# A change to a kernel

A Trainium2 kernel in Tile. Each change is traced through the code before it is run; then its result is given, and at the end why.

## The inputs

From the reference program:

~~~python
kernel_name = 'mk_hybrid_d4_jaxref_r8_8521d3'
~~~

The reference program's inputs, by name, type and shape:

~~~text
L0_attn_a_X: float32 [8, 512, 128]
L0_attn_a_Wq: float32 [128, 128]
L0_attn_a_Wv: float32 [128, 128]
L0_attn_a_q_norm_w: float32 [16, 8]
L0_attn_a_v_norm_w: float32 [16, 8]
L0_attn_b_Wq: float32 [128, 128]
L0_attn_b_Wk: float32 [128, 128]
L0_attn_b_Wv: float32 [128, 128]
L0_ffn_gate_w: float32 [8, 128]
L0_ffn_expert_bias: float32 [8]
L0_ffn_w_up: float32 [8, 512, 128]
L0_ffn_w_down: float32 [8, 128, 512]
L1_attn_a_Wqkv: float32 [128, 384]
L1_attn_a_bqkv: float32 [384]
L1_attn_a_Wout: float32 [128, 128]
L1_attn_a_bout: float32 [128]
L1_attn_b_Wk: float32 [128, 128]
L1_attn_b_Wq: float32 [128, 128]
L1_attn_b_Wv: float32 [128, 128]
L1_ffn_Wg: float32 [128, 8]
L1_ffn_bg: float32 [8]
L1_ffn_W1: float32 [8, 128, 512]
L1_ffn_b1: float32 [8, 512]
L1_ffn_W2: float32 [8, 512, 128]
L1_ffn_b2: float32 [8, 128]
L2_attn_a_Wq: float32 [128, 128]
L2_attn_a_bq: float32 [128]
L2_attn_a_Wk: float32 [128, 128]
L2_attn_a_bk: float32 [128]
L2_attn_a_Wv: float32 [128, 128]
L2_attn_a_bv: float32 [128]
L2_attn_a_Wo: float32 [128, 128]
L2_attn_a_bo: float32 [128]
L2_attn_b_w_qkv: float32 [128, 384]
L2_attn_b_w_proj: float32 [128, 128]
L2_attn_b_b_proj: float32 [128]
L2_attn_b_ln_gamma: float32 [128]
L2_attn_b_ln_beta: float32 [128]
L2_ffn_w_gate: float32 [352, 128]
L2_ffn_w_up: float32 [352, 128]
L2_ffn_w_down: float32 [128, 352]
L3_attn_a_qkv_w: float32 [384, 128]
L3_attn_a_qkv_b: float32 [384]
L3_attn_a_proj_w: float32 [128, 128]
L3_attn_a_proj_b: float32 [128]
L3_attn_b_w_norm_in: float32 [128]
L3_attn_b_w_norm_out: float32 [128]
L3_attn_b_router_w1: float32 [128, 64]
L3_attn_b_router_w2: float32 [64, 3]
L3_attn_b_router_b2: float32 [3]
L3_attn_b_ttt_w1: float32 [128, 32]
L3_attn_b_ttt_b1: float32 [32]
L3_attn_b_ttt_w2: float32 [32, 32]
L3_attn_b_ttt_b2: float32 [32]
L3_attn_b_lambdas: float32 [8]
L3_attn_b_slr_wq1: float32 [128, 32]
L3_attn_b_slr_wq2: float32 [128, 32]
L3_attn_b_slr_wk1: float32 [128, 32]
L3_attn_b_slr_wk2: float32 [128, 32]
L3_attn_b_slr_wv: float32 [128, 32]
L3_attn_b_slr_wo: float32 [32, 128]
L3_attn_b_slr_lam: float32 []
L3_attn_b_landmarks: float32 [64, 128]
L3_attn_b_mix_w: float32 [256, 128]
L3_attn_b_bus_compress: float32 [128, 128]
L3_attn_b_bus_expand: float32 [128, 128]
L3_attn_b_bus_publish: float32 [128, 128]
L3_ffn_w_gate: float32 [352, 128]
L3_ffn_w_up: float32 [352, 128]
L3_ffn_w_down: float32 [128, 352]
~~~

## The kernel

This version passes the check below. Parts that the changes do not touch are left out, as marked.

~~~python
from contextlib import ExitStack
import numpy as np
import concourse.bass as bass
import concourse.tile as tile
from concourse import mybir
from concourse.masks import make_identity
from concourse._compat import with_exitstack
F32 = mybir.dt.float32
BF16 = mybir.dt.bfloat16
I32 = mybir.dt.int32
AF = mybir.ActivationFunctionType
ALU = mybir.AluOpType
AX = mybir.AxisListType
P = 128
B, S, D, H, HD = 8, 512, 128, 16, 8
NT = S // P
EXPERTS, HID = 8, 512
FF = 352
CH = [(0, 128), (128, 128), (256, 96)]
# ... lines 20 to 27 stand in the diff
N_CONST = C_ROW1 + 1
def _constants():
    c = np.zeros((P, N_CONST), np.float32)
    p, f = np.arange(P)[:, None], np.arange(P)[None, :]
    c[:, C_MASK + 384 : C_MASK + 512] = np.where(f <= p, 0.0, NEG)
    c[:, C_LIN : C_LIN + P] = p <= f
    c[:, C_BD : C_BD + P] = p // HD == f // HD
    inv = (1.0 / np.float32(10000.0) ** (np.arange(0, HD, 2, dtype=np.float32) / HD)).astype(np.float32)
    ang = np.arange(S, dtype=np.float32)[:, None] * inv[None, :]
# ... lines 37 to 46 stand in the diff
    c[:, C_SINB : C_SINB + B * HD] = sin[:B].reshape(-1)
    c[:, C_PRIO : C_PRIO + EXPERTS] = np.arange(EXPERTS, 0, -1)
    c[:, C_IOTA : C_IOTA + P] = f
    c[:, C_STEP : C_STEP + B * NT] = P * np.arange(B * NT)
    c[:, C_ROW1] = np.arange(P) + 1
    return c
def bc(ap, axis, n):
    ap = ap.unsqueeze(axis)
    shape = list(ap.shape)
    shape[axis] = n
    return ap.to_broadcast(shape)
class Net:
    def __init__(self, ctx, tc, a):
# ... lines 60 to 63 left out
        self.aw = ctx.enter_context(tc.tile_pool(name="aw", bufs=2))
# ... lines 65 to 75 left out
        for b in range(1, B):
            nc.sync.dma_start(self.xb(b), xd[:, b * NT : (b + 1) * NT, :])
        self.ident = g.tile([P, P], F32, name="ident")
        make_identity(nc, self.ident)
        self.identbf = g.tile([P, P], BF16, name="identbf")
        nc.vector.tensor_copy(self.identbf, self.ident)
# ... lines 82 to 88 stand in the diff
        self.least = g.tile([P, 2], F32, name="least")
        nc.gpsimd.memset(self.least[:, 0:1], 1e-12)
# ... lines 91 to 98 stand in the diff
        return self.xn[:, b * NT : (b + 1) * NT, :]
    def xTb(self, b):
        return self.xT[:, b * S : (b + 1) * S]
    def cc(self, at, n):
        return self.c[:, at : at + n]
    def sc(self):
        return self.p_sc.tile([P, 2, 512], F32, tag="sc", name="sc")
    def av(self):
        return self.bank("av")
    def m(self):
        return self.bank("m")
    def bank(self, name):
        return self.p_b.tile([P, 512], F32, tag="bank", name=name)
    def small(self, shape, tag):
# ... lines 113 to 119 stand in the diff
        src = self.a[key]
        t = self.aw.tile([P, 768], F32, tag="rows", name=key)
        self.nc.scalar.dma_start(t[:, : src.shape[1]], src.partition_broadcast(P))
        return t
    def add_x(self, b, what):
        self.nc.vector.tensor_tensor(self.xb(b), self.xb(b), what, ALU.add)
# ... lines 126 to 133 left out
    def stats(self, src, eps):
        nc = self.nc
        st = self.small([P, NT, 6], "bnst")
        mv = self.small([P, NT, 2], "bnmv")
# ... lines 138 to 143 left out
    def norm(self, out, src, eps=LN_EPS):
        mv, rs = self.stats(src, eps)
        for t in range(NT):
            self.nc.vector.tensor_scalar(
                out[:, t, :], src[:, t, :], mv[:, t, 0:1], rs[:, t : t + 1], ALU.subtract, ALU.mult
            )
    def transposed(self, out, src, act=False):
        nc = self.nc
        pt = self.m()
        for t in range(NT):
            nc.tensor.transpose(pt[:, t * P : (t + 1) * P], src[:, t, :], self.ident)
        if act:
            nc.scalar.copy(out, pt)
        else:
            nc.vector.tensor_copy(out, pt)
# ... lines 159 to 172 left out
    def linear_attention(self):
        nc = self.nc
        w = self.weights("l0a_w")
        with self.tc.tile_pool(name="l0a", bufs=2) as pool, self.tc.tile_pool(
            name="l0a_fix", bufs=1
        ) as fix, self.tc.manual_schedule():
# ... lines 179 to 208 left out
                        box["ss"] = pool.tile([P, P], F32, tag="ss", name="ss")
# ... lines 210 to 267 left out
            def chunk_steps(b, box):
# ... lines 269 to 310 left out
                def weigh(t):
                    tok = slice(t * P, (t + 1) * P)
# ... lines 313 to 335 left out
                def copy():
                    box["oT"] = pool.tile([P, S], F32, tag="oT", name="oT")
                    nc.scalar.activation(box["oT"], box["o"], AF.Copy, scale=cols[:, 1:2])
                def finish():
                    pt = self.m()
                    for t in range(NT):
                        tok = slice(t * P, (t + 1) * P)
                        nc.tensor.transpose(pt[:, tok], box["oT"][:, tok], self.ident)
                    self.add_x(b, pt.rearrange("p (t d) -> p t d", t=NT))
                steps = [lambda: scores(0), lambda: carry(0)]
# ... lines 346 to 354 left out
            for b in range(B):
                main, finish = chunk_steps(b, box)
                sides = []
                if tail is not None:
                    sides.append((0.2, [tail]))
                if b + 1 < B:
                    box = {}
                    sides.append((1.0, begin_steps(b + 1, box)))
                self.together(main, *sides)
                tail = finish
            tail()
# ... lines 366 to 373 stand in the diff
    def moe_load(self, key):
        nc, a = self.nc, self.a
        w1 = self.moe_pool.tile([P, EXPERTS * self.W1], F32, tag="w1", name=f"{key}_w1")
        w2 = self.moe_pool.tile([P, EXPERTS * HID], F32, tag="w2", name=f"{key}_w2")
        for w, name in ((w1, f"{key}_w1"), (w2, f"{key}_w2")):
            n = w.shape[1]
            for q in range(4):
                cols = slice(q * n // 4, (q + 1) * n // 4)
# ... lines 382 to 387 left out
    def first_max(self, pool, w, one, tag):
# ... lines 389 to 392 left out
        key = pool.tile([P, n, EXPERTS], F32, tag="key", name="key")
# ... lines 394 to 399 left out
    def moe(self, ws, first):
# ... lines 401 to 403 left out
        N = B * NT
        KT = K * N
        TILES = KT + EXPERTS - 1
        with self.tc.tile_pool(name="moe", bufs=2) as pool, self.tc.tile_pool(
            name="moe_fix", bufs=1
        ) as fix, self.tc.tile_pool(name="moe_dram", bufs=1, space=bass.MemoryType.DRAM) as dram:
            xd = dram.tile([N * P, D], F32, tag="xd", name="xd")
            yd = dram.tile([TILES * P, D], F32, tag="yd", name="yd")
            def f(shape, tag, dt=F32):
                return fix.tile(shape, dt, tag=tag, name=tag)
# ... lines 414 to 479 left out
            tiles = f([P, EXPERTS], "tiles")
# ... lines 481 to 539 left out
                def weights(i):
                    e = nc.vector.value_load(
                        ei[0:1, 0, i : i + 1], min_val=0, max_val=(EXPERTS - 1) * self.W1
                    )
                    w1c[i] = pool.tile([P, self.W1], F32, tag="w1c", name="w1c", bufs=3)
                    nc.vector.tensor_copy(w1c[i], w1[:, bass.ds(e, self.W1)])
# ... lines 546 to 601 left out
            for b in range(B):
# ... lines 603 to 611 left out
                if first:
                    o = pool.tile([P, NT, D], F32, tag="o", name="o")
                    for t in range(NT):
                        j = b * NT + t
                        nc.scalar.activation(o[:, t, :], got[0][:, t, :], AF.Copy, scale=share[:, j : j + 1])
                        nc.vector.scalar_tensor_tensor(
                            o[:, t, :], got[1][:, t, :], share[:, N + j : N + j + 1], o[:, t, :], ALU.mult, ALU.add
                        )
                    self.norm(o, o)
                    nc.vector.tensor_tensor(o, o, self.xnb(b), ALU.add)
# ... lines 622 to 627 stand in the diff
    )
    FULL = (
# ... lines 630 to 636 stand in the diff
        def begin():
            box["nm"] = pool.tile([P, NT, 16], F32, tag="nm", name="nm")
            if causal:
                box["pm"] = pool.tile([P, 16, 10], F32, tag="pm", name="pm")
        def unit(g, jp, u):
            ss = [self.bank("mx") for _ in range(2)]
            if causal:
                for s in ss:
                    if len(units[u]) == 2:
                        out, mask = s[:, 256:512], self.maskbf
                    else:
# ... lines 648 to 661 stand in the diff
                    )
            for k, s in enumerate(ss):
                h = 4 * g + 2 * jp + k
                if causal:
                    at = (0, 4, 8)[u]
                    n = sum(x[1] for x in units[u])
                    nc.vector.tensor_reduce(
                        box["pm"][:, h, at : at + n // P],
# ... lines 670 to 675 left out
        def end():
            if causal:
                for t, at, n in ((3, 0, 4), (2, 4, 3), (0, 7, 1), (1, 8, 2)):
                    nc.vector.tensor_reduce(
                        box["nm"][:, t, :], box["pm"][:, :, at : at + n], AX.X, ALU.max, negate=True
                    )
        def place():
# ... lines 683 to 711 stand in the diff
            wide = sum(x[2] for x in units[u])
            e = pool.tile([P, 2, S], F32, tag="e", name="e", bufs=bufs)
            nc.scalar.activation(e[:, :, 0:wide], s[:, :, 0:wide], AF.Exp, scale=scale)
            if causal:
                for _, _, _, col in units[u]:
                    nc.gpsimd.affine_select(
                        out=e[:, :, col : col + P],
                        in_=e[:, :, col : col + P],
# ... lines 720 to 725 left out
            return e
        def weigh(g, u, es):
            if u == 0:
# ... lines 729 to 737 stand in the diff
                        skip_group_check=True,
                    )
        def copy(g):
            acc[g, "T"] = pool.tile([P, S], F32, tag="avT", name="avT", bufs=1)
            nc.scalar.copy(acc[g, "T"], acc[g])
        def turn(g):
            pt = self.bank("m")
            for t in range(NT):
                tok = slice(t * P, (t + 1) * P)
                nc.tensor.transpose(pt[:, tok], acc[g, "T"][:, tok], self.ident)
            done(g, pt.rearrange("p (t j c) -> p t j c", t=NT, j=4))
        es = {}
        def first(g, u):
# ... lines 751 to 764 left out
        def rest():
            while late:
                late.pop(0)()
        steps = []
# ... lines 769 to 780 left out
    def mha(self, key, rope, biases, eps=None, post=None):
        nc, a = self.nc, self.a
        w = self.weights(f"{key}_w")
        rows = self.rows(f"{key}_rows")
        if biases:
            cols = self.aw.tile([P, 4], F32, tag="cols", name=f"{key}_cols")
# ... lines 787 to 819 stand in the diff
                    if rope:
                        nc.vector.scalar_tensor_tensor(
                            nat, ps, cols[:, 2 * which : 2 * which + 1], self.cc(C_COS, S), ALU.add, ALU.mult
                        )
# ... lines 824 to 830 stand in the diff
                        nc.tensor.matmul(pr, lhsT=w[:, at + P : at + 2 * P], rhs=xT, start=True, stop=True)
                        rot = pool.tile([P, S], F32, tag="rot", name="rot")
                        nc.vector.scalar_tensor_tensor(
# ... lines 834 to 842 stand in the diff
                    at = (4 if rope else 2) * P
                    for t in range(NT):
                        nc.tensor.matmul(
                            pv[:, t * P : (t + 1) * P],
                            lhsT=xT[:, t * P : (t + 1) * P],
                            rhs=w[:, at : at + P],
                            start=True,
# ... lines 850 to 882 stand in the diff
                        box["attn"] = pool.tile([P, NT, D], F32, tag="attn", name="attn")
                    den = self.one_over(o, eps)
                    nc.vector.tensor_tensor(
                        box["attn"][:, :, 32 * g : 32 * g + 32].rearrange("p t (j d) -> p t j d", j=4),
                        o[:, :, :, 0:HD],
                        bc(den, 3, HD),
                        ALU.mult,
                    )
                def finish():
                    at = (5 if rope else 3) * P
                    o = self.project(pool, box["attn"], w[:, at : at + P], key)
                    out = pool.tile([P, NT, D], F32, tag="attn", name="out")
                    nc.vector.tensor_tensor(out, o, bc(rows[:, P : 2 * P], 1, NT), ALU.add)
# ... lines 896 to 905 stand in the diff
                sides = []
                if tail is not None:
# ... lines 908 to 915 stand in the diff
    def post_norm(self, pool, b, out, rows):
        nc = self.nc
        nc.gpsimd.tensor_tensor(out, out, self.xnb(b), ALU.add)
        y = pool.tile([P, NT, D], F32, tag="attnT", name="y")
        self.norm(y, out)
        nc.vector.tensor_tensor(y, y, bc(rows[:, 2 * P : 3 * P], 1, NT), ALU.mult)
        nc.vector.tensor_tensor(y, y, bc(rows[:, 3 * P : 4 * P], 1, NT), ALU.add)
# ... lines 923 to 1004 stand in the diff
                    nc.gpsimd.tensor_tensor(y, y, self.xnb(b), ALU.add)
                    st = self.small([P, 6], "b_st")
                    mv = self.small([P, 2], "b_mv")
# ... lines 1008 to 1041 stand in the diff
    def batch_attention(self):
        nc = self.nc
        w = self.weights("l1a_w")
        rows = self.rows("l1a_rows")
        n = NT * D
        with self.tc.tile_pool(name="l1a", bufs=1) as fix, self.tc.tile_pool(name="l1a_p", bufs=2) as pool:
            qk = fix.tile([P, 2, B, n], F32, tag="qk", name="qk")
            v = fix.tile([P, B, n], F32, tag="v", name="v")
            sc = fix.tile([P, B, NT * H, B], F32, tag="scores", name="scores")
            nc.gpsimd.memset(sc, NEG)
            for b in range(B):
                self.ln(b)
                for t in range(NT):
                    ps = self.sc()
                    tok = self.xTb(b)[:, t * P : (t + 1) * P]
# ... lines 1057 to 1102 left out
            for k in range(B):
                for i in range(k, B, 4):
                    m = min(4, B - i)
                    vv = v[:, i - k : i - k + m].rearrange("p i (h d) -> p (i h) d", d=HD)
                    wt = bc(sc[:, i : i + m, :, k].rearrange("p i h -> p (i h)"), 2, HD)
# ... lines 1108 to 1124 left out
        scale = D**-0.5
        with self.tc.tile_pool(name="l1b", bufs=2) as pool:
# ... lines 1127 to 1174 left out
        box = {}
        def tile(name, w):
            return pool.tile([P, w], F32, tag=f"{tag}_{name}", name=f"{tag}_{name}")
# ... lines 1178 to 1212 left out
        with self.tc.tile_pool(name=f"{key}_raw", bufs=1) as pool, self.tc.manual_schedule():
# ... lines 1214 to 1233 left out
        with self.tc.tile_pool(name="fp4", bufs=1) as pool, self.tc.manual_schedule():
# ... lines 1235 to 1240 left out
            def norm(b):
                rs, shift = norms.pop(b)
                for t in range(NT):
                    nc.scalar.activation(
                        self.xnb(b)[:, t, :],
                        self.xb(b)[:, t, :],
                        AF.Identity,
                        bias=shift[:, t : t + 1],
                        scale=rs[:, t : t + 1],
                    )
                xq[b] = self.quantize_steps(pool, self.xnb(b).rearrange("p t d -> p (t d)"), NT * D, "qx")
# ... lines 1252 to 1319 left out
    def hybrid(self):
        nc, a = self.nc, self.a
        w = self.weights("l3b_w")
        rows = self.rows("l3b_rows")
        wq, wk, wv, r1 = w[:, 0:64], w[:, 64:128], w[:, 128:160], w[:, 160:224]
# ... lines 1325 to 1327 left out
        wo, land, r2 = w[0:32, 929:1057], w[0:64, 1057:1185], w[0:64, 1185:1188]
        with self.tc.tile_pool(name="l3b", bufs=1) as fix, self.tc.tile_pool(name="l3b_p", bufs=2) as pool:
# ... lines 1330 to 1379 left out
            spread = fix.tile([B, 2, B], F32, tag="spread", name="spread")
# ... lines 1381 to 1404 left out
            for b in range(B):
# ... lines 1406 to 1485 left out
                col = self.small([P, 1], "bus")
# ... lines 1487 to 1489 left out
                col = self.small([P, 1], "bus")
# ... lines 1491 to 1493 left out
                col = self.small([P, 1], "bus")
# ... lines 1495 to 1501 left out
    def run(self, out, first=0, upto=16):
# ... lines 1503 to 1522 left out
        with self.tc.tile_pool(name="moe_w", bufs=1) as self.moe_pool:
# ... lines 1524 to 1527 left out
        with self.tc.tile_pool(name="ffn_w", bufs=1) as self.ffn_pool:
# ... lines 1529 to 1538 left out
def _packed(i):
    f = {k: np.asarray(v) for k, v in i.items()}
    swap = np.arange(D) ^ 1
    def cat(*parts):
        return np.concatenate([np.asarray(p) for p in parts], axis=1)
    def row(*parts):
        return np.concatenate([np.asarray(p).reshape(-1) for p in parts])[None, :]
    def low(p):
        out = np.zeros((P, p.shape[1]), np.float32)
        out[: p.shape[0]] = p
        return out
# ... lines 1550 to 1563 stand in the diff
    d["moe0_w1"] = first_weights(f["L0_ffn_w_up"].transpose(0, 2, 1), np.zeros((EXPERTS, HID), np.float32))
    d["moe0_w2"] = f["L0_ffn_w_down"].reshape(EXPERTS, D, 4, P).transpose(3, 0, 2, 1).reshape(P, -1)
    d["moe0_small"] = f["L0_ffn_gate_w"].T
    d["moe0_row"] = row(f["L0_ffn_expert_bias"])
    d["moe1_w1"] = first_weights(f["L1_ffn_W1"], f["L1_ffn_b1"])
    d["moe1_w2"] = f["L1_ffn_W2"].reshape(EXPERTS, 4, P, D).transpose(2, 0, 1, 3).reshape(P, -1)
    d["moe1_small"] = f["L1_ffn_Wg"]
    d["moe1_row"] = row(f["L1_ffn_bg"])
    d["moe1_b2"] = row(f["L1_ffn_b2"])
    w, bq = f["L1_attn_a_Wqkv"], f["L1_attn_a_bqkv"]
# ... lines 1574 to 1582 stand in the diff
    rope_layer(
# ... lines 1584 to 1590 stand in the diff
        gate, up, down = (f[f"{name}_ffn_w_{part}"] for part in ("gate", "up", "down"))
        pad = np.zeros((2, 3 * P, D), np.float32)
        pad[0, :FF], pad[1, :FF] = gate, up
        d[f"{key}_w"] = cat(pad.reshape(6, P, D).transpose(1, 0, 2).reshape(P, -1), down)
    h = {k[len("L3_attn_b_") :]: v for k, v in f.items() if k.startswith("L3_attn_b_")}
    d["l3b_w"] = cat(
        h["slr_wq1"], h["slr_wq2"], h["slr_wk1"], h["slr_wk2"], h["slr_wv"], h["router_w1"],
        h["mix_w"][:D], h["mix_w"][D:], h["bus_compress"], h["bus_publish"], h["bus_expand"],
# ... lines 1599 to 1603 left out
def kernel(**inputs):
# ... lines 1605 to 1608 left out
    for name, a in _packed(inputs).items():
        arrays[f"in_{name}"] = a
        args[name] = nc.dram_tensor(f"in_{name}", a.shape, mybir.dt.from_np(a.dtype), kind="ExternalInput").ap()
# ... lines 1612 to 1616 left out
~~~

## The check

Each version is built for the chip and then run in the instruction-level simulator with its race detector on. The run must end, and the outputs must be finite and agree with the reference within bounds. A version can fail by a data race, a semaphore race, a deadlock, NaN or inf, wrong values, a read of memory that it has not written, or a refusal by the build. The simulator fills memory that was never written with NaN and refuses most reads of bytes that still belong to an earlier tile. Tile gives a tile its slot at its first write; tiles of one tag take their slots in the order in which the code first writes them, while other ready work may be reordered; a deadlock over slots is found when the kernel is built. The race detector takes semaphore waits and drains, with what follows from them, as order. Queue order serves between TensorE's matmuls and transposes, except in the row-tile case below; on another engine it does not order a compute instruction's write after an earlier compute instruction's read, whatever the distance. It also counts as data races, when nothing orders them, two engines on one PSUM bank and 32-partition quadrant, reads included; two matmuls from different row tiles of one tiling mode into one bank and quadrant; and two Pool instructions in which different Q7 cores both read or both write the same 16 partitions, the cores being counted from each operand's start partition. A wait on an engine's compute instruction covers its earlier compute instructions. Most reads of SBUF or PSUM bytes last written under another tensor's name are refused, padding included.

## Change 1, to the kernel above

~~~diff
--- before.py
+++ after.py
@@ -20,8 +20,8 @@
 NEG = -1e30
 LN_EPS = 1e-5
 SIXTH_UP = float(np.nextafter(np.float32(1.0 / 6.0), np.float32(1.0)))
-C_MASK, C_LIN, C_BD, C_COS, C_SIN, C_ONE1, C_ONE8, C_RSEL, C_COSB, C_SINB, C_PRIO = (
-    0, 512, 640, 768, 1280, 1792, 1793, 1794, 1798, 1862, 1926
+C_MASK, C_LIN, C_BD, C_COS, C_SIN, C_RSEL, C_COSB, C_SINB, C_PRIO = (
+    0, 512, 640, 768, 1280, 1792, 1796, 1860, 1924
 )
 C_IOTA = C_PRIO + EXPERTS
 C_STEP, C_ROW1 = C_IOTA + 128, C_IOTA + 160
@@ -37,10 +37,8 @@
     cos = np.repeat(np.cos(ang), 2, axis=1).astype(np.float32)
     sin = np.repeat(np.sin(ang), 2, axis=1).astype(np.float32)
     sin[:, 0::2] *= -1.0
-    c[:, C_COS : C_COS + S] = np.tile(cos.T, (H, 1))
-    c[:, C_SIN : C_SIN + S] = np.tile(sin.T, (H, 1))
-    c[:, C_ONE1] = np.arange(P) % 32 == 1
-    c[:, C_ONE8] = np.arange(P) % 32 == 8
+    c[:, C_COS : C_COS + S] = np.repeat(cos.T, H, axis=0)
+    c[:, C_SIN : C_SIN + S] = np.repeat(sin.T, H, axis=0)
     for r in range(4):
         c[:, C_RSEL + r] = np.arange(P) % 32 // HD == r
     c[:, C_COSB : C_COSB + B * HD] = cos[:B].reshape(-1)
@@ -82,7 +80,7 @@
         self.maskbf = g.tile([P, 2 * P], BF16, name="maskbf")
         for k in range(2):
             nc.vector.tensor_copy(self.maskbf[:, k * P : (k + 1) * P], self.cc(C_MASK + 384, P))
-        self.mhalf = g.tile([P, P], F32, name="mhalf")
+        self.mhalf = g.tile([P, NT], F32, name="mhalf")
         nc.gpsimd.memset(self.mhalf, -0.5)
         self.ones = g.tile([P, P], F32, name="ones")
         nc.gpsimd.memset(self.ones, 1.0)
@@ -91,8 +89,6 @@
         nc.gpsimd.memset(self.least[:, 1:2], -1e-12)
         self.half = g.tile([P, 1], I32, name="half")
         nc.gpsimd.memset(self.half, 0x00400000)
-        self.inv128 = g.tile([P, P], F32, name="inv128")
-        nc.gpsimd.memset(self.inv128, 1.0 / P)
     def xb(self, b):
         return self.x[:, b * NT : (b + 1) * NT, :]
     def xnb(self, b):
@@ -113,7 +109,7 @@
         return self.sm.tile(shape, F32, tag=tag, name=tag)
     def weights(self, key):
         src = self.a[key]
-        t = self.aw.tile([P, 1536], F32, tag="aw", name=key)
+        t = self.aw.tile([P, 1188], F32, tag="aw", name=key)
         self.nc.sync.dma_start(t[:, : src.shape[1]], src)
         return t
     def rows(self, key):
@@ -366,8 +362,9 @@
     @staticmethod
     def together(main, *sides):
         at = [((i + 1) / len(main), 0, f) for i, f in enumerate(main)]
-        for k, (share, side) in enumerate(sides):
-            at += [((i + 0.5) / len(side) * share, k + 1, f) for i, f in enumerate(side)]
+        for k, (to, side, *rest) in enumerate(sides):
+            begin = rest[0] if rest else 0
+            at += [((i + 0.5) / len(side) * (to - begin) + begin, k + 1, f) for i, f in enumerate(side)]
         for _, _, f in sorted(at, key=lambda x: x[:2]):
             f()
     W1 = HID + 4
@@ -622,6 +619,7 @@
                     self.add_x(b, o)
                 else:
                     self.add_x(b, got[0])
+    ROWS, DEEP = 72, 74
     CAUSAL = (
         (((0, 0, 512, 0),), ((1, 128, 384, 0), (3, 384, 128, 384)), ((2, 256, 256, 0),)),
         (((3, 512, 0),), ((2, 384, 0), (0, 128, 384)), ((1, 256, 0),)),
@@ -630,7 +628,44 @@
         tuple(((t, 0, 512, 0),) for t in range(4)),
         tuple(((t, 512, 0),) for t in range(4)),
     )
-    def max_steps(self, pool, qbf, kbf, qpad, causal):
+    VW = 9 * H + 24
+    def thirds_tiles(self, pool):
+        nc = self.nc
+        sets = []
+        for i in range(2):
+            qs = [pool.tile([self.DEEP, 2048], BF16, tag=f"q{i}{g}", name=f"q{i}{g}") for g in range(4)]
+            ks = [pool.tile([self.DEEP, 2048], BF16, tag=f"k{i}{g}", name=f"k{i}{g}") for g in range(4)]
+            for k in ks:
+                nc.gpsimd.memset(k, 1.0)
+            sets.append((qs, ks))
+        return sets
+    def value_tiles(self, pool, n):
+        tiles = []
+        for i in range(n):
+            v = pool.tile([P, NT, self.VW], F32, tag=f"vaug{i}", name=f"vaug{i}")
+            self.nc.gpsimd.memset(v, 1.0)
+            tiles.append(v)
+        return tiles
+    def thirds(self, pool, x, bufs=None):
+        nc = self.nc
+        t = pool.tile([P, 3, S], BF16, tag="thirds", name="thirds")
+        r = pool.tile([P, S], F32, tag="rot", name="left", bufs=bufs)
+        nc.scalar.copy(t[:, 0, :], x)
+        nc.gpsimd.tensor_tensor(r, x, t[:, 0, :], ALU.subtract)
+        nc.scalar.copy(t[:, 1, :], r)
+        nc.gpsimd.tensor_tensor(t[:, 2, :], r, t[:, 1, :], ALU.subtract)
+        return t
+    def load_thirds(self, tile, d, g, which):
+        v = d[:, g * 2048 : (g + 1) * 2048]
+        if which == 0:
+            src = bass.AP(tensor=v.tensor, offset=v.offset, ap=[[0, 3]] + [list(k) for k in v.ap])
+            self.nc.sync.dma_start(tile[0 : self.ROWS, :], src)
+            return
+        for r in range(3):
+            u = v[8 * r : 8 * r + 8]
+            src = bass.AP(tensor=u.tensor, offset=u.offset, ap=[[0, 3]] + [list(k) for k in u.ap])
+            self.nc.sync.dma_start(tile[24 * r : 24 * r + 24, :], src)
+    def max_steps(self, pool, dram, qs, ks, head, causal):
         nc = self.nc
         units = (self.CAUSAL if causal else self.FULL)[1]
         box = {}
@@ -648,14 +683,13 @@
                         n = units[u][0][1]
                         out, mask = s[:, n - P : n], self.maskbf[:, 0:P]
                     nc.tensor.matmul(out, lhsT=self.identbf, rhs=mask, start=True, stop=False, skip_group_check=True)
-            for t, n, col in units[u]:
-                for k, s in enumerate(ss):
-                    j = 2 * jp + k
-                    rows = slice(32 * j, 32 * j + 32)
+            for k, s in enumerate(ss):
+                q, key = (head(x[g][0 : self.ROWS], 2 * jp + k) for x in (qs, ks))
+                for t, n, col in units[u]:
                     nc.tensor.matmul(
                         s[:, col : col + n],
-                        lhsT=qbf[rows, g, t * P : (t + 1) * P],
-                        rhs=kbf[rows, g, 0:n],
+                        lhsT=q[:, t, :],
+                        rhs=key[:, 0 : n // P, :],
                         start=not causal,
                         stop=True,
                         skip_group_check=True,
@@ -683,29 +717,39 @@
             pt = self.bank("m")
             for t in range(NT):
                 nc.tensor.transpose(pt[0:16, t * P : (t + 1) * P], box["nm"][:, t, :], self.ident)
-            mT = pool.tile([16, S], F32, tag="mT", name="mT")
-            nc.vector.tensor_copy(mT, pt[0:16, :])
+            mT = pool.tile([16, 2, S], BF16, tag="mT", name="mT", bufs=1)
+            nc.vector.tensor_copy(mT[:, 0, :], pt[0:16, :])
+            nc.vector.tensor_tensor(mT[:, 1, :], pt[0:16, :], mT[:, 0, :], ALU.subtract)
+            d = dram.tile([2, 16 * S], BF16, tag="shift", name="shift")
+            nc.sync.dma_start(d.rearrange("r (h n) -> h r n", h=16), mT)
             for g in range(4):
-                nc.sync.dma_start(qpad[1:P:32, g, :], mT[4 * g : 4 * g + 4, :])
+                dst = qs[g][self.ROWS : self.DEEP]
+                if causal:
+                    nc.sync.dma_start(dst, d[:, g * 2048 : (g + 1) * 2048])
+                else:
+                    for r in range(2):
+                        nc.sync.dma_start(
+                            dst[r : r + 1],
+                            d[r, g * 2048 : (g + 1) * 2048].rearrange("(q t n) -> t q n", q=4, t=4),
+                        )
         steps = [begin]
         for g in range(4):
             for u in range(len(units)):
                 steps += [lambda g=g, jp=jp, u=u: unit(g, jp, u) for jp in range(2)]
         return steps + [end, place]
-    def exp_steps(self, pool, qpad, kpad, vaug, scale, causal, done, bufs):
+    def exp_steps(self, pool, qs, ks, head, vaug, scale, causal, done, bufs):
         nc = self.nc
         units = (self.CAUSAL if causal else self.FULL)[0]
         acc, late = {}, []
         def scores(g, jp, u):
             s = self.sc()
-            for t, at, n, col in units[u]:
-                for jj in range(2):
-                    j = 2 * jp + jj
-                    rows = slice(32 * j, 32 * j + 32)
+            for jj in range(2):
+                q, key = (head(x[g], 2 * jp + jj) for x in (qs, ks))
+                for t, at, n, col in units[u]:
                     nc.tensor.matmul(
                         s[:, jj, col : col + n],
-                        lhsT=kpad[rows, g, t * P : (t + 1) * P],
-                        rhs=qpad[rows, g, at : at + n],
+                        lhsT=key[:, t, :],
+                        rhs=q[:, at // P : (at + n) // P, :],
                         start=True,
                         stop=True,
                     )
@@ -729,9 +773,10 @@
                 acc[g] = self.bank("av")
             for t, at, n, col in units[u]:
                 for j in range(4):
+                    first = 9 * (4 * g + j)
                     nc.tensor.matmul(
                         acc[g][32 * j : 32 * j + 32, at : at + n],
-                        lhsT=vaug[:, t, 4 * g + j, :],
+                        lhsT=vaug[:, t, first : first + 32],
                         rhs=es[j // 2][:, j % 2, col : col + n],
                         start=u == 0,
                         stop=u == len(units) - 1,
@@ -787,33 +832,19 @@
             nc.scalar.dma_start(cols, a[f"{key}_cols"])
         with self.tc.tile_pool(name=f"{key}_fix", bufs=1) as fix, self.tc.tile_pool(
             name=f"{key}_p", bufs=2
-        ) as pool, self.tc.manual_schedule():
-            pads, bfs, vaugs = [], [], []
-            for i in range(2):
-                qpad = fix.tile([P, 4, S], F32, tag=f"qpad{i}", name=f"qpad{i}")
-                kpad = fix.tile([P, 4, S], F32, tag=f"kpad{i}", name=f"kpad{i}")
-                qbf = fix.tile([P, 4, S], BF16, tag=f"qbf{i}", name=f"qbf{i}")
-                kbf = fix.tile([P, 4, S], BF16, tag=f"kbf{i}", name=f"kbf{i}")
-                nc.gpsimd.memset(qbf, 0.0)
-                nc.gpsimd.memset(kbf, 0.0)
-                nc.gpsimd.memset(qpad, 0.0)
-                nc.vector.memset(kpad, 0.0)
-                nc.vector.tensor_scalar(kpad, kpad, self.cc(C_ONE1, 1), None, ALU.add)
-                pads.append((qpad, kpad))
-                bfs.append((qbf, kbf))
-            for i in range(3):
-                vaug = fix.tile([P, NT, H, 32], F32, tag=f"vaug{i}", name=f"vaug{i}")
-                nc.gpsimd.memset(vaug, 1.0)
-                vaugs.append(vaug)
-            nats = {}
-            def spread(dst, src):
-                for g in range(4):
-                    nc.sync.dma_start(dst[0:P:4, g, :], src[32 * g : 32 * g + 32, :])
+        ) as pool, self.tc.tile_pool(
+            name=f"{key}_d", bufs=2, space=bass.MemoryType.DRAM
+        ) as dram, self.tc.manual_schedule():
+            sets = self.thirds_tiles(fix)
+            vaugs = self.value_tiles(fix, 3)
+            stored = {}
+            def head(t, j):
+                return t[:, j * S : (j + 1) * S].rearrange("p (t n) -> p t n", t=NT)
             def project_steps(b):
                 xT = self.xTb(b)
+                nats = {}
                 def one(which):
-                    nat = pool.tile([P, S], F32, tag=f"nat{which}", name=f"nat{which}")
-                    nats[b, which] = nat
+                    nat = nats[which] = pool.tile([P, S], F32, tag="nat", name="nat")
                     ps = self.bank("m")
                     at = which * 2 * P if rope else which * P
                     nc.tensor.matmul(ps, lhsT=w[:, at : at + P], rhs=xT, start=True, stop=True)
@@ -824,7 +855,7 @@
                     else:
                         nc.scalar.copy(nat, ps)
                 def two(which):
-                    nat = nats[b, which]
+                    nat = nats[which]
                     if rope:
                         at = which * 2 * P
                         pr = self.bank("m")
@@ -834,9 +865,10 @@
                             rot, pr, cols[:, 2 * which + 1 : 2 * which + 2], self.cc(C_SIN, S), ALU.add, ALU.mult
                         )
                         nc.gpsimd.tensor_tensor(nat, nat, rot, ALU.add)
-                    natbf = pool.tile([P, S], BF16, tag="natbf", name="natbf")
-                    nc.gpsimd.tensor_copy(natbf, nat)
-                    spread(bfs[b % 2][which], natbf)
+                def store(which):
+                    d = stored[b, which] = dram.tile([24, 16 * S], BF16, tag=f"d{which}", name=f"d{which}")
+                    t = self.thirds(pool, nats[which])
+                    nc.sync.dma_start(d.rearrange("(a d) (h n) -> (d h) a n", a=3, h=16), t)
                 def values():
                     vaug = vaugs[b % 3]
                     pv = self.bank("m")
@@ -850,33 +882,32 @@
                             stop=True,
                         )
                     pv = pv.rearrange("p (t h d) -> p t h d", t=NT, h=H)
+                    to = vaug[:, :, 0 : 9 * H].rearrange("p t (h d) -> p t h d", h=H)[:, :, :, 0:HD]
                     if biases:
                         nc.vector.tensor_tensor(
-                            vaug[:, :, :, 0:HD],
-                            pv,
-                            bc(rows[:, 0:P].rearrange("p (h d) -> p h d", h=H), 1, NT),
-                            ALU.add,
+                            to, pv, bc(rows[:, 0:P].rearrange("p (h d) -> p h d", h=H), 1, NT), ALU.add
                         )
                     else:
-                        nc.scalar.copy(vaug[:, :, :, 0:HD], pv)
+                        nc.scalar.copy(to, pv)
                 return [
                     lambda: self.norm(self.xnb(b), self.xb(b)),
                     lambda: self.transposed(xT, self.xnb(b), act=True),
                     lambda: one(0),
                     lambda: two(0),
                     lambda: one(1),
+                    lambda: store(0),
                     lambda: two(1),
                     values,
+                    lambda: store(1),
                 ]
+            def load_steps(b):
+                def load(g):
+                    for which in range(2):
+                        self.load_thirds(sets[b % 2][which][g], stored[b, which], g, which)
+                return [lambda g=g: load(g) for g in range(4)]
             def shift_steps(b):
-                qpad, kpad = pads[b % 2]
-                qbf, kbf = bfs[b % 2]
-                def begin():
-                    spread(qpad, nats.pop((b, 0)))
-                    spread(kpad, nats.pop((b, 1)))
-                return [begin] + self.max_steps(pool, qbf, kbf, qpad, True)
+                return self.max_steps(pool, dram, *sets[b % 2], head, True)
             def attend_steps(b):
-                qpad, kpad = pads[b % 2]
                 box = {}
                 def done(g, o):
                     if g == 0:
@@ -896,10 +927,11 @@
                     if post is not None:
                         out = post(pool, b, out, rows)
                     nc.gpsimd.tensor_tensor(self.xb(b), self.xb(b), out, ALU.add)
-                return self.exp_steps(pool, qpad, kpad, vaugs[b % 3], HD**-0.5, True, done, 5), finish
-            for f in project_steps(0):
+                return self.exp_steps(pool, *sets[b % 2], head, vaugs[b % 3], HD**-0.5, True, done, 4), finish
+            for f in project_steps(0) + load_steps(0):
                 f()
-            self.together(shift_steps(0), (0.9, project_steps(1)))
+            self.together(shift_steps(0), (0.7, project_steps(1)), (0.9, load_steps(1), 0.7))
+            loads = []
             tail = None
             for b in range(B):
                 main, finish = attend_steps(b)
@@ -908,8 +940,15 @@
                     sides.append((0.3, [tail]))
                 if b + 1 < B:
                     sides.append((0.9, shift_steps(b + 1)))
+                if loads:
+                    sides.append((0.05, loads))
                 if b + 2 < B:
-                    sides.append((1.0, project_steps(b + 2)))
+                    loads = load_steps(b + 2)
+                    sides.append((0.7, project_steps(b + 2)))
+                    sides.append((0.97, loads[0:3], 0.7))
+                    loads = loads[3:]
+                else:
+                    loads = []
                 self.together(main, *sides)
                 tail = finish
             tail()
@@ -923,82 +962,91 @@
         return y
     def block_attention(self):
         nc = self.nc
-        w = self.weights("l0b_w").rearrange("p (a g c) -> p a g c", a=3, g=16)
-        with self.tc.tile_pool(name="l0b", bufs=2) as pool, self.tc.manual_schedule():
+        w = self.weights("l0b_w")[:, 0 : 3 * D].rearrange("p (a m c) -> p a m c", a=3, m=4)
+        with self.tc.tile_pool(name="l0b_fix", bufs=1) as fix, self.tc.tile_pool(
+            name="l0b", bufs=2
+        ) as pool, self.tc.tile_pool(
+            name="l0b_d", bufs=2, space=bass.MemoryType.DRAM
+        ) as dram, self.tc.manual_schedule():
+            sets = self.thirds_tiles(fix)
+            vaugs = self.value_tiles(fix, 2)
+            def head(t, q):
+                return t.rearrange("p (t q e) -> p t q e", t=4, q=4)[:, :, q, :]
             def prepare_steps(b):
                 x4 = self.xTb(b).rearrange("p (q j n) -> p q j n", q=4, j=4)
+                qs, ks = sets[b % 2]
                 box = {}
-                def begin():
-                    for which, tag in enumerate(("qpad", "kpad", "vpad")):
-                        box[which] = pool.tile([P, 4, S], F32, tag=tag, name=tag, bufs=1 if which == 2 else 2)
-                    for tag in ("qbf", "kbf"):
-                        box[tag] = pool.tile([P, 4, S], BF16, tag=tag, name=tag, bufs=1)
-                    box["vaug"] = pool.tile([P, NT, H, 32], F32, tag="vaug", name="vaug")
-                    self.norm(self.xnb(b), self.xb(b))
-                def one(which, gg):
-                    pad = box[which]
-                    view = pad.rearrange("p q (g n) -> p q g n", n=32)
-                    pc = self.bank("m").rearrange("p (g q n) -> p g q n", g=4, q=4)
-                    for gi in range(4):
+                def one(which):
+                    ps = box["ps"] = self.bank("m")
+                    view = ps.rearrange("p (q m n) -> p q m n", q=4, m=4)
+                    for m in range(4):
                         for j in range(4):
                             nc.tensor.matmul(
-                                pc[32 * j : 32 * j + 32, gi, :, :],
-                                lhsT=w[:, which, 4 * gg + gi, :],
+                                view[32 * j : 32 * j + 32, :, m, :],
+                                lhsT=w[:, which, m, :],
                                 rhs=x4[:, :, j, :],
                                 start=True,
                                 stop=True,
                             )
-                    dst = view[:, :, 4 * gg : 4 * gg + 4, :].rearrange("p q g n -> p g q n")
-                    if which == 0:
-                        nc.vector.tensor_copy(dst, pc)
+                    nat = box["nat"] = pool.tile([P, S], F32, tag="nat", name="nat")
+                    if which == 1:
+                        nc.vector.tensor_copy(nat, ps)
                     else:
-                        add = self.cc(C_ONE1 if which == 1 else C_ONE8, 1)
-                        nc.scalar.activation(dst, pc, AF.Identity, bias=add)
-                def low(which):
-                    nc.gpsimd.tensor_copy(box[("qbf", "kbf")[which]], box[which])
-                def values(g):
+                        nc.scalar.copy(nat, ps)
+                def store(which):
+                    d = box[which] = dram.tile([24, 16 * S], BF16, tag=f"d{which}", name=f"d{which}")
+                    t = self.thirds(pool, box["nat"], 1)
+                    for a in range(3):
+                        nc.sync.dma_start(
+                            d[8 * a : 8 * a + 8].rearrange("d (k n) -> k d n", k=16), t[:, a, :]
+                        )
+                def load(g):
+                    for which in range(2):
+                        self.load_thirds(sets[b % 2][which][g], box[which], g, which)
+                def values():
                     pt = self.bank("m")
-                    for t in range(NT):
-                        tok = slice(t * P, (t + 1) * P)
-                        nc.tensor.transpose(pt[:, tok], box[2][:, g, tok], self.ident)
-                    nc.scalar.copy(
-                        box["vaug"][:, :, 4 * g : 4 * g + 4, :], pt.rearrange("p (t j c) -> p t j c", t=NT, j=4)
-                    )
-                steps = [begin, lambda: self.transposed(self.xTb(b), self.xnb(b), act=True)]
-                for which in range(3):
-                    steps += [lambda which=which, gg=gg: one(which, gg) for gg in range(4)]
-                    if which < 2:
-                        steps.append(lambda which=which: low(which))
-                shift = []
-                def shift_begin():
-                    shift.extend(self.max_steps(pool, box["qbf"], box["kbf"], box[0], False))
-                n = 1 + 4 * 2 * 4 + 2
-                steps.append(shift_begin)
-                late = [lambda i=i: shift[i]() for i in range(n)]
-                for g in range(4):
-                    late.insert(4 + 8 * g, lambda g=g: values(g))
-                return steps + late, box
-            def attend_steps(b, box):
+                    for q in range(4):
+                        tok = slice(q * P, (q + 1) * P)
+                        nc.tensor.transpose(pt[:, tok], box["nat"][:, tok], self.ident)
+                    to = vaugs[b % 2][:, :, 0 : 9 * H].rearrange("p t (j q d) -> p t j q d", j=4, q=4)
+                    for q in range(4):
+                        nc.scalar.copy(
+                            to[:, :, :, q, 0:HD].rearrange("p t j d -> p j t d"),
+                            pt[:, q * P : (q + 1) * P].rearrange("p (j t d) -> p j t d", j=4, t=4),
+                        )
+                steps = [
+                    lambda: self.norm(self.xnb(b), self.xb(b)),
+                    lambda: self.transposed(self.xTb(b), self.xnb(b), act=True),
+                    lambda: one(0),
+                    lambda: store(0),
+                    lambda: one(1),
+                    lambda: store(1),
+                    lambda: one(2),
+                    values,
+                ]
+                steps += [lambda g=g: load(g) for g in range(4)]
+                return steps, self.max_steps(pool, dram, qs, ks, head, False)
+            def attend_steps(b):
                 done_box = {}
                 def done(g, o):
                     if g == 0:
                         done_box["on"] = pool.tile([P, 4, 4, NT, HD], F32, tag="on", name="on", bufs=1)
                     den = self.one_over(o)
                     nc.vector.tensor_tensor(
-                        done_box["on"][:, :, g, :, :].rearrange("p j t d -> p t j d"),
+                        done_box["on"][:, :, g, :, :].rearrange("p q t d -> p t q d"),
                         o[:, :, :, 0:HD],
                         bc(den, 3, HD),
                         ALU.mult,
                     )
                 def finish():
                     on = done_box["on"]
-                    y = pool.tile([P, NT, D], F32, tag="y", name="y", bufs=1)
-                    yv = y.rearrange("p q (t g d) -> p q t g d", t=NT, g=4)
+                    y = pool.tile([P, NT, D], F32, tag="nat", name="y")
+                    yv = y.rearrange("p q (t m d) -> p q t m d", t=NT, m=4)
                     for j in range(4):
-                        for g4 in range(4):
-                            src = on[32 * g4 : 32 * g4 + 32, j, :, :, :]
-                            dst = yv[32 * j : 32 * j + 32, :, :, g4, :]
-                            if (j + g4) % 2:
+                        for m in range(4):
+                            src = on[32 * m : 32 * m + 32, :, j, :, :]
+                            dst = yv[32 * j : 32 * j + 32, :, :, m, :]
+                            if (j + m) % 2:
                                 nc.vector.tensor_copy(dst, src)
                             else:
                                 nc.scalar.copy(dst, src)
@@ -1008,34 +1056,35 @@
                     nc.vector.bn_stats(st, y.rearrange("p t d -> p (t d)"))
                     nc.vector.bn_aggr(mv, st)
                     ps = self.bank("m")
-                    nc.tensor.matmul(ps[:, 0:1], lhsT=self.inv128, rhs=mv[:, 0:1], start=True, stop=True)
+                    nc.tensor.matmul(ps[:, 0:1], lhsT=self.ones, rhs=mv[:, 0:1], start=True, stop=True)
                     mean = self.small([P, 1], "b_mean")
-                    nc.vector.tensor_copy(mean, ps[:, 0:1])
+                    nc.vector.tensor_scalar(mean, ps[:, 0:1], 1.0 / P, None, ALU.mult)
                     dev = self.small([P, 1], "b_dev")
                     nc.vector.tensor_tensor(dev, mv[:, 0:1], mean, ALU.subtract)
                     nc.vector.tensor_tensor(dev, dev, dev, ALU.mult)
                     nc.vector.tensor_tensor(dev, dev, mv[:, 1:2], ALU.add)
                     ps = self.bank("m")
-                    nc.tensor.matmul(ps[:, 0:1], lhsT=self.inv128, rhs=dev, start=True, stop=True)
+                    nc.tensor.matmul(ps[:, 0:1], lhsT=self.ones, rhs=dev, start=True, stop=True)
                     var = self.small([P, 1], "b_var")
-                    nc.vector.tensor_copy(var, ps[:, 0:1])
+                    nc.vector.tensor_scalar(var, ps[:, 0:1], 1.0 / P, None, ALU.mult)
                     rs = self.small([P, 1], "b_rs")
                     self.rsqrt(rs, var, LN_EPS)
                     nc.vector.tensor_scalar(y, y, mean, rs, ALU.subtract, ALU.mult)
                     nc.gpsimd.tensor_tensor(self.xb(b), self.xb(b), y, ALU.add)
-                return self.exp_steps(pool, box[0], box[1], box["vaug"], 1.0, False, done, 4), finish
-            steps, box = prepare_steps(0)
-            for f in steps:
+                return self.exp_steps(pool, *sets[b % 2], head, vaugs[b % 2], 1.0, False, done, 3), finish
+            steps, shift = prepare_steps(0)
+            for f in steps + shift:
                 f()
             tail = None
             for b in range(B):
-                main, finish = attend_steps(b, box)
+                main, finish = attend_steps(b)
                 sides = []
                 if tail is not None:
                     sides.append((0.3, [tail]))
                 if b + 1 < B:
-                    steps, box = prepare_steps(b + 1)
-                    sides.append((0.95, steps))
+                    steps, shift = prepare_steps(b + 1)
+                    sides.append((0.25, steps))
+                    sides.append((0.97, shift, 0.27))
                 self.together(main, *sides)
                 tail = finish
             tail()
@@ -1550,14 +1599,12 @@
     d = {"X": f["L0_attn_a_X"], "consts": _constants()}
     d["l0a_w"] = cat(f["L0_attn_a_Wq"].T, f["L0_attn_a_Wv"].T)
     d["l0a_cols"] = np.stack([f["L0_attn_a_q_norm_w"].reshape(-1), f["L0_attn_a_v_norm_w"].reshape(-1)], axis=1)
-    pad = np.zeros((P, 3, 16, 32), np.float32)
-    for k, name in enumerate(("Wq", "Wk", "Wv")):
-        wt = f[f"L0_attn_b_{name}"].T.reshape(D, 16, 8)
-        if k < 2:
-            pad[:, k, :, 0:32:4] = wt
-        else:
-            pad[:, k, :, 0:8] = wt
-    d["l0b_w"] = pad.reshape(P, -1)
+    d["l0b_w"] = cat(
+        *(
+            f[f"L0_attn_b_{name}"].T.reshape(D, 4, 4, HD).transpose(0, 2, 1, 3).reshape(D, D)
+            for name in ("Wq", "Wk", "Wv")
+        )
+    )
     def first_weights(w, b):
         b = b.reshape(EXPERTS, 4, P).transpose(2, 0, 1)
         return np.concatenate([w.transpose(1, 0, 2), b], axis=2).reshape(P, -1)
@@ -1574,9 +1621,11 @@
     d["l1a_w"] = cat(w, w[:, 0:128][:, swap], w[:, 128:256][:, swap], f["L1_attn_a_Wout"])
     d["l1a_rows"] = row(bq, bq[0:128][swap], bq[128:256][swap], f["L1_attn_a_bout"])
     d["l1b_w"] = cat(f["L1_attn_b_Wq"], f["L1_attn_b_Wk"], f["L1_attn_b_Wv"])
+    by_dim = np.arange(D).reshape(H, HD).T.reshape(-1)
+    turned = swap[by_dim]
     def rope_layer(key, wq, wk, wv, wo, bq, bk, bv, bo):
-        d[f"{key}_w"] = cat(wq.T, wq.T[:, swap], wk.T, wk.T[:, swap], wv.T, wo.T)
-        d[f"{key}_cols"] = np.stack([bq, bq[swap], bk, bk[swap]], axis=1)
+        d[f"{key}_w"] = cat(wq.T[:, by_dim], wq.T[:, turned], wk.T[:, by_dim], wk.T[:, turned], wv.T, wo.T)
+        d[f"{key}_cols"] = np.stack([bq[by_dim], bq[turned], bk[by_dim], bk[turned]], axis=1)
         d[f"{key}_rows"] = row(bv, bo)
     rope_layer("l2a", *(f[f"L2_attn_a_{n}"] for n in ("Wq", "Wk", "Wv", "Wo", "bq", "bk", "bv", "bo")))
     w, bq = f["L3_attn_a_qkv_w"], f["L3_attn_a_qkv_b"]
@@ -1584,7 +1633,8 @@
         "l3a", w[:128], w[128:256], w[256:], f["L3_attn_a_proj_w"],
         bq[:128], bq[128:256], bq[256:], f["L3_attn_a_proj_b"],
     )
-    d["l2b_w"] = cat(f["L2_attn_b_w_qkv"], f["L2_attn_b_w_proj"])
+    w = f["L2_attn_b_w_qkv"]
+    d["l2b_w"] = cat(w[:, 0:D][:, by_dim], w[:, D : 2 * D][:, by_dim], w[:, 2 * D :], f["L2_attn_b_w_proj"])
     b_proj = f["L2_attn_b_b_proj"]
     d["l2b_rows"] = row(np.zeros_like(b_proj), b_proj, f["L2_attn_b_ln_gamma"], f["L2_attn_b_ln_beta"])
     for key, name in (("l2f", "L2"), ("l3f", "L3")):
~~~

### Trace

1. Hunks in order.
- Constants: `C_ONE1`/`C_ONE8` dropped and offsets moved; `C_COS`/`C_SIN` rows go from tile to repeat.
- `mhalf` becomes [P, NT], `inv128` goes, tag `aw` becomes 1188 wide.
- `together` takes an optional begin.
- New helpers: `thirds_tiles` (16 BF16 tiles [74, 2048]), `value_tiles` (VW = 168), `thirds`, `load_thirds`.
- `max_steps`/`exp_steps`: contraction over 72/74 rows; `mT` in two BF16 parts; DRAM tag `shift`; `weigh` takes 32 columns at stride 9.
- `mha`: tag `nat`, DRAM tags `d0`/`d1`, `load_steps`, `e` bufs 5 to 4.
- `block_attention`: new layout, `e` bufs 4 to 3, `y` on tag `nat`, `ones` with 1/P.
- `_packed`: l0b, rope and l2b weight orders.

2. Constants. The offsets are 1792 + 4 = 1796, + 64 = 1860, + 64 = 1924; consistent. The widest printed use of `aw` is l3b, `w[0:64, 1185:1188]`, which fits exactly; l0b is now 384 and rope layers 768. Whether a left-out line uses `mhalf` wider than 4, or `inv128`, is not visible.

3. Rope order. `by_dim[16d+h] = 8h+d`, so projection row 16d+h is dim d of head h. `np.repeat(cos.T, H, axis=0)` gives row 16d+h = cos of d. The rotated weights use `swap[by_dim]`, the rotated biases too, and l2b's q and k use `by_dim`. Consistent.

4. Is the mha store right? In `"(a d) (h n) -> (d h) a n"` the d stride is 8192 = 16·512, so (d h) merges into 128 entries of stride 512, matching partition 16d+h. Slice g·2048 holds heads 4g..4g+3, and `head` takes 512 of it. Agrees with `h = 4 * g + 2 * jp + k`.

5. Do the three-way products pair up? The q source repeats all 24 rows three times: row 24r+8a+d is q_a[d]. The k loads put three copies of `v[8r:8r+8]` at 24r: row 24r+8c+d is k_r[d]. All nine products occur once. Row 73 is the last. K rows 72 and 73 stay 1.0 from the memset, because loads write rows 0:72 only. Q rows 72:74 come from `place`, and `max_steps` slices `[0 : self.ROWS]`, so nothing unwritten is read there.

6. Shift. `mT[:, 0]` is rounded -max and `mT[:, 1]` the remainder; the subtract has only one PSUM input. Any leftover error is common to numerator and denominator of the softmax, and is small. In the full case the source `(q t n) -> t q n` matches tile layout (t q e).

7. Block attention, traced with indices. Weight column in group m is 8t+d for original group 4t+m. `one` writes partition 32j+8t+d, free q·128+32m+n. The store uses k = 4j+t, so d column = (4j+t)·512+q·128+32m+n. Slice g is j, and inside it is (t q e) with e = 32m+n; `head` selects q. Tokens are t·128+32m+n, the old 32·(4t+m)+n. The transposed values have free q·128+(j t d) and go to vaug head 4j+q. `weigh` with g = j and inner index q reads `9 * (4 * g + j)`: same head. `done` stores [q, g, t, d]; `finish` reads `on[32m.., :, j]` and writes partition 32j, feature (t m d) = 8(4t+m)+d. Right.

8. Can the 32-column window overrun? Last head: 9·15 = 135, to 167 < 168. Column 9h+8 remains 1 because only 0:HD of each nine is rewritten. Rows 9..31 of each quadrant now hold finite sums of neighbours' values and are not used; `one_over` is left out but took column 8 already.

9. TensorE. Contractions of 72, 74 and 128 all start at partition 0, so distinct row tiles no longer share a bank. Outputs at 32j are legal column tiles. The causal mask matmul still has `start=True` and the following ones False; swapping the k and t loops keeps each bank's order. A start by one m clears bits of its quadrant, but nothing accumulates there afterwards, and data stays, as the Trainium skill's PSUM page says.

10. Do mha loads overwrite q/k still needed? Iteration b loads b+2 into `sets[b % 2]`, which attend(b) reads. Times are 0.7+(i+0.5)/3·0.27: 0.745, 0.835, 0.925 for groups 0, 1, 2. If the left-out list walks g in order, groups 0 and 1 are scored by about 0.25 and 0.5, and group 2 by about 0.75, before 0.925. Group 3 waits for the next iteration at 0.025, while its shift unit starts near (19.5/27)·0.9 = 0.65. The store ends at 8.5/9·0.7 = 0.66, before 0.745. First trip: load(1) runs in the prologue between 0.7 and 0.9. Last: at b = 6 the pending list is passed before `loads = []`, and b = 7 has none.

11. Tags. mha `nat`: q in slot A, k in B; `store(0)` comes before the next q. l0b, `nat` bufs 2: one(2) sits at 0.135, tail's `y` at 0.15, `values` at 0.156. Does `y` evict the v tile? q A, k B, v A, so `y` takes B, whose last reader `store(1)` is at 0.115. No circular wait. `rot` is written and read within one step. DRAM `d0` for b+2 is stored after the loads of b, which were written in earlier steps.

12. `e` bufs 3 in l0b. Each unit makes two tiles and `weigh` needs both. If the previous `weigh` stands between the two score steps, three are enough; if after both, the second score step's `Exp` has to wait for that `weigh`. Those step lines are left out, so this stays open.

13. DMA. Several pairs differ in rank, such as [3,24,2048] to [72,2048] and [128,512] to [16,8,512], with equal counts. `rows` already broadcasts a [1, n] source into a 2-D tile. SBUF sides keep partitions in dim 0, as the Trainium skill's DMA page requires. The hand-built source keeps `v.tensor`, so the DRAM read is still attached to the stored tile. No more than a few thousand descriptors arise.

14. Space. mha fixed: 65,536+8,064 = 73,600 against 73,728, and its pool shrinks. l0b: q/k 65,536, vaug 5,376, nat 4,096, thirds 6,144, rot 2,048, mT 2,048, e 12,288, nm 512, on 2,048, avT 2,048: 102,144. Globals visible: x, xn, xT 49,152, consts 8,372, small constants about 1,900, aw and rows about 15,700: about 75,100. If the moe weights (16,512+16,384) are live, the sum is about 210,140 against about 208 KiB, with the small pool not included. Tight, and the full total cannot be formed.

15. Engines. `thirds` uses ScalarE and Pool on SBUF, and both Pool operands start at partition 0. `ones` with 1/P gives the same mean. `values` copies use three free dims. All legal.

16. Weighing. Layouts, lifetimes and initialisation agree. The riskiest new access is the load into `sets[b % 2]` during attend(b), closed by `loads[0:3], 0.7` with group 3 postponed, given the group order. Remaining doubt is three `e` slots, then l0b space; neither is shown to fail. The forecast is a pass.

Verdict before the run: it passes the check (chance of passing: 75 in 100).

### Result

The version passed the check. It also gave the right result on a Trainium2 chip.

## Why change 1 passed

A near version was refused by the build:

~~~text
AssertionError: matmul output partition dimension mismatch: expected 128 (lhsT free dimension), but got 32
  line 1580, in run: moe_layers[n]()
  line 1081, in block_attention: f()
  line 1024, in <lambda>: lambda: one(0),
  line 988, in one: nc.tensor.matmul(
~~~

From that version to this one (the hunks that bear on the fault; 11 others are left out):

~~~diff
--- before.py
+++ after.py
@@ -114,5 +110,5 @@
     def weights(self, key):
         src = self.a[key]
-        t = self.aw.tile([P, 1536], F32, tag="aw", name=key)
+        t = self.aw.tile([P, 1188], F32, tag="aw", name=key)
         self.nc.sync.dma_start(t[:, : src.shape[1]], src)
         return t
@@ -967,5 +963,5 @@
     def block_attention(self):
         nc = self.nc
-        w = self.weights("l0b_w").rearrange("p (a m c) -> p a m c", a=3, m=4)
+        w = self.weights("l0b_w")[:, 0 : 3 * D].rearrange("p (a m c) -> p a m c", a=3, m=4)
         with self.tc.tile_pool(name="l0b_fix", bufs=1) as fix, self.tc.tile_pool(
             name="l0b", bufs=2
~~~

The easiest place to break was the weight view in `block_attention`. `weights` returns the whole slot tile, 1188 columns here, although `l0b_w` now fills only 3·128 = 384. The slice `[:, 0 : 3 * D]` before the rearrange with `a=3, m=4` gives c = 384/12 = 32. So `w[:, which, m, :]` supplies 32 stationary columns for the 32 output partitions of `view[32 * j : 32 * j + 32, :, m, :]`.

The near version rearranged the full 1536-column tile: c = 1536/12 = 128, which is the message's "expected 128 (lhsT free dimension), but got 32", raised at `one(0)`. Narrowing the tag alone would not have helped, since 1188/12 = 99. The old kernel needed no slice: its padded `l0b_w` had 3·16·32 = 1536 columns, exactly the tile width. The deciding rule, that output partitions equal the lhsT free size, comes from the message.

Elsewhere, the 32-column value window ends at 135 + 32 = 167, inside `VW` = 168. In `mha`, groups 0 to 2 of batch b+2 are loaded late in iteration b and group 3 in the next. The order of scoring steps stands in left-out lines.

The trace in hindsight. Step 7 decided most of it by following the layout from weight columns to `finish`. It took 32-column groups for granted, however: neither it nor step 2, which noted "l0b is now 384", tied that width to the slice that cuts the 1188-column tile. The near version failed exactly there.

Steps 10 and 12 rested on left-out step lists. Step 14's 102,144 bytes for the l0b pools and about 210,140 in all recount correctly, with the small pool unseen. The result settles three doubts: three `e` slots do not deadlock, the space fits, and no left-out line breaks on the narrower `mhalf` or the missing `inv128`.

To carry over. When packed weights shrink but still sit in a shared, wider tile, check that the view is cut to the filled columns before it is rearranged by group counts, and compare the resulting lhsT width with the output's partitions.
